# A change to a kernel

A Trainium2 kernel in raw Bass. Each change is traced through the code before it is run; then its result is given, and at the end why.

## The inputs

From the reference program:

~~~python
kernel_name = 'mk_xattn_seq_d2_seqx_r4_999e5a'
~~~

The reference program's inputs, by name, type and shape:

~~~text
x: float32 [1, 2048, 256]
ctx_768: float32 [1, 1601, 192]
L0_xattn_W_proj: float32 [192, 256]
L0_xattn_b_proj: float32 [256]
L0_xattn_g_state: float32 [256]
L0_xattn_beta_state: float32 [256]
L0_xattn_g_input: float32 [256]
L0_xattn_beta_input: float32 [256]
L0_xattn_g_out: float32 [256]
L0_xattn_beta_out: float32 [256]
L0_xattn_W_u: float32 [512, 256]
L0_xattn_b_u: float32 [256]
L0_xattn_W_r: float32 [512, 256]
L0_xattn_b_r: float32 [256]
L0_xattn_W_n: float32 [512, 256]
L0_xattn_b_n: float32 [256]
L1_xattn_ln1_g: float32 [256]
L1_xattn_ln1_b: float32 [256]
L1_xattn_ln2_g: float32 [256]
L1_xattn_ln2_b: float32 [256]
L1_xattn_ln3_g: float32 [256]
L1_xattn_ln3_b: float32 [256]
L1_xattn_sa_wq: float32 [256, 256]
L1_xattn_sa_bq: float32 [256]
L1_xattn_sa_wk: float32 [256, 256]
L1_xattn_sa_bk: float32 [256]
L1_xattn_sa_wv: float32 [256, 256]
L1_xattn_sa_bv: float32 [256]
L1_xattn_sa_wo: float32 [256, 256]
L1_xattn_sa_bo: float32 [256]
L1_xattn_ca_wq: float32 [256, 256]
L1_xattn_ca_bq: float32 [256]
L1_xattn_ca_wk: float32 [256, 192]
L1_xattn_ca_bk: float32 [256]
L1_xattn_ca_wv: float32 [256, 192]
L1_xattn_ca_bv: float32 [256]
L1_xattn_ca_wo: float32 [256, 256]
L1_xattn_ca_bo: float32 [256]
L1_xattn_mlp_w1: float32 [1024, 256]
L1_xattn_mlp_b1: float32 [1024]
L1_xattn_mlp_w2: float32 [256, 1024]
L1_xattn_mlp_b2: float32 [256]
~~~

## The kernel

This version passes the check below. Parts that the changes do not touch are left out, as marked.

~~~python
from contextlib import ExitStack
import numpy as np
import concourse.bass as bass
from concourse import mybir
F32 = mybir.dt.float32
BF16 = mybir.dt.bfloat16
I32 = mybir.dt.int32
ALU = mybir.AluOpType
ACT = mybir.ActivationFunctionType
AX = mybir.AxisListType.X
P = 128
T = 2048
L = 1601
D = 256
CTX = 192
KC = CTX // 2
TILES = T // P
CHUNK = 512
CHUNKS = T // CHUNK
TPC = CHUNK // P
LT = -(-L // P)
LLAST = L - (LT - 1) * P
HEADS, HD = 16, 16
GROUPS = 4
GH = HEADS // GROUPS
HID = 4 * D
SCALE = HD ** -0.5
SCALE0 = D ** -0.5
EPS = 1e-5
# ... lines 30 to 42 left out
ROWS0 = ["L0_xattn_b_proj", "L0_xattn_b_u", "L0_xattn_b_n", "L0_xattn_g_out", "L0_xattn_beta_out",
         "L1_xattn_ca_bv"]
ROWS1 = ["L1_xattn_sa_bv", "L1_xattn_sa_bo", "L1_xattn_ca_bo", "L1_xattn_mlp_b2"]
# ... lines 46 to 51 left out
class Map:
    def __init__(self, nc, start, end):
        self.nc, self.at, self.end = nc, start, end
    def region(self, nbytes):
        off = self.at
        self.at += -(-nbytes // 32) * 32
        assert self.at <= self.end, (self.at, self.end)
        return off
    def put(self, name, shape, dt, off):
        return self.nc.alloc_sbuf_tensor_at(name, shape, dt, offset=off)
    def new(self, name, shape, dt):
        size = 2 if dt == BF16 else 4
        return self.put(name, shape, dt, self.region(int(np.prod(shape[1:])) * size))
class Chain:
    def __init__(self, eng, sem):
        self.eng, self.sem, self.base, self.n = eng, sem, 0, 0
# ... lines 68 to 71 left out
def wait(eng, s, value):
    if not isinstance(value, int) or value > 0:
        eng.wait_ge(s, value)
def pieces(keys):
    return [(n, min(CHUNK, keys - n)) for n in range(0, keys, CHUNK)]
# ... lines 77 to 80 left out
def build(nc, ctx, d, out):
# ... lines 82 to 84 left out
    ident = m.new("ident", [P, P], F32)
# ... lines 86 to 89 left out
    X = m.new("X", [P, TILES, D], F32)
    small = m.new("small", [P, 256], F32)
# ... lines 92 to 94 left out
    oQST = m.region(HEADS * CHUNK * 2)
    oP = m.region(4 * 2 * CHUNK * 4)
    oON = m.region(GROUPS * CHUNK * 4 + 2 * CHUNK * 4)
    oREC = m.region(CHUNK * 4)
    oWOP = m.region(GROUPS * D * 4)
# ... lines 100 to 106 stand in the diff
    QST = m.put("QST", [P, HEADS, CHUNK], BF16, oQST)
    PX = m.put("PX", [P, 4, 2, CHUNK], F32, oP)
# ... lines 109 to 112 left out
    XH = m.put("XH", [P, TPC, D], F32, oXH)
    HC = m.put("HC", [P, 2, CHUNK], F32, oXH + TPC * D * 4)
# ... lines 115 to 126 stand in the diff
    ctxT = s.new("ctxT", [KC, 2, L], F32)
    tokF = s.new("tokF", [P, 2, L], F32)
    tokT = s.new("tokT", [P, LT, D], F32)
# ... lines 130 to 132 left out
    PT = s.new("PT", [P, LT, P], F32)
    rows0 = s.new("rows0", [P, len(ROWS0), D], F32)
    s = Map(nc, oQST, oP)
# ... lines 136 to 142 stand in the diff
    W0 = m.put("W0", [P, 3, 4, D], F32, oON)
    UZ = m.put("UZ", [P, D], F32, oREC)
    CZ = m.put("CZ", [P, D], F32, oREC + D * 4)
    CD = m.put("CD", [P, D], F32, oWOP)
    E1 = m.put("E1", [P, D], F32, oWOP + D * 4)
    E2 = m.put("E2", [P, D], F32, oWOP + 2 * D * 4)
    PS = ctx.enter_context(nc.psum_tensor("PS", [P, 8, CHUNK], F32))
# ... lines 150 to 154 left out
    def col(name, c=0):
        i = 2 * COLS.index(name) + c
        return cols[:, i:i + 1]
    def row(name):
        if name in ROWS0:
            return rows0[:, ROWS0.index(name), :]
# ... lines 161 to 175 stand in the diff
        mlp_taken out_ready flag_row flag wop g_q g_scores g_max g_rows g_split g_stored g_chain""".split()
    A = [{n: sem(f"{('self', 'cross')[a]}_{n}") for n in per} for a in range(2)]
    s_kst = [[sem(f"k_stack{a}_{g}") for g in range(GROUPS)] for a in range(2)]
    s_qst = [[sem(f"q_stack{a}_{g}") for g in range(GROUPS)] for a in range(2)]
    NKS = (TILES, LT)
    KEYS = (T, L)
# ... lines 182 to 194 stand in the diff
        for g in range(GROUPS):
            if g or c is not None:
# ... lines 197 to 204 left out
    def _(sp):
# ... lines 206 to 209 left out
        sp.dma_start(cols[:], d["cols"]).then_inc(S["const_loaded"], 16)
        for i in range(len(ROWS0)):
            sp.dma_start(rows0[:, i, :], d["rows0"][i, :].partition_broadcast(P)).then_inc(S["const_loaded"], 16)
# ... lines 213 to 220 left out
        sp.dma_start(X[:], d["x"].rearrange("(n p) d -> p n d", p=P)).then_inc(S["x_loaded"], 16)
# ... lines 222 to 227 left out
        with sp.Fori(1, TILES // 2) as k:
            for par in range(2):
                sp.wait_ge(S["l0_scores"], 2 * k - 1 + par)
                sp.dma_start(XT[:, par], d["xT"].rearrange("(c p) t -> p c t", p=P)
                             [:, :, bass.ds((2 * k + par) * P, P)]).then_inc(s_xt[par], 16)
        sp.wait_ge(S["wop_cleared"], 1)
        for j in range(GH):
            sp.dma_start(WOP[32 * j:32 * j + HD, :, :],
                         d["sawo"].rearrange("(g j d) n -> j d g n", g=GROUPS, j=GH)[j]) \
# ... lines 237 to 245 stand in the diff
                for b, part in enumerate(KBLOCK):
                    sp.dma_start(KST[a][b * HD:(b + 1) * HD, g * GH:(g + 1) * GH, 0:KEYS[a]],
                                 kd[a][part, g * GH * HD:(g + 1) * GH * HD, :]
                                 .rearrange("(j d) n -> d j n", j=GH)).then_inc(s_kst[a][g], 16)
            if a == 1:
                sp.wait_ge(A[0]["pv"], CHUNKS * GROUPS * NKS[0])
                sp.wait_ge(S["v_cross_stored"], 16)
                sp.dma_start(V[:, 0:LT].rearrange("p k h e -> p (k h e)"), vd).then_inc(S["v_cross_loaded"], 16)
                sp.dma_start(W2[:], d["w2T"].rearrange("(c p) n -> p c n", p=P)).then_inc(S["w2_loaded"], 16)
                sp.wait_ge(A[0]["y"], CHUNKS * TPC)
                for j in range(GH):
# ... lines 257 to 263 stand in the diff
                    sp.dma_start(QST[b * HD:(b + 1) * HD, g * GH:(g + 1) * GH, :],
                                 qd[a][part, g * GH * HD:(g + 1) * GH * HD, bass.ds(c * CHUNK, CHUNK)]
# ... lines 266 to 268 left out
            with sp.If(bounded < 1):
                with sp.Fori(0, CHUNKS) as c:
                    for g in range(GROUPS):
                        if g:
                            sp.wait_ge(A[a]["g_max"], (c * GROUPS + g) * GH * TPC)
# ... lines 274 to 277 left out
                sp.wait_ge(A[a]["g_stored"], 16 * CHUNKS)
            def load_stack(c, g, first):
                if not first:
                    sp.wait_ge(A[a]["scores"], ((c - 1) * steps + (g + 1) * NKS[a]) * 2)
                load_q(c, g, s_qst[a][g])
                sp.dma_start(QST[SROW:NROW, g * GH:(g + 1) * GH, :],
                             sd[a][:, g * GH:(g + 1) * GH, bass.ds(c * CHUNK, CHUNK)]).then_inc(s_qst[a][g], 16)
# ... lines 285 to 290 left out
    def _(gp):
        gp.memset(V[:], 0.0).then_inc(S["v_cleared"], 1)
        gp.wait_ge(S["v_cleared"], 1)
        gp.memset(V[:, :, :, HD:HD + 1], 1.0).then_inc(S["v_cleared"], 1)
        def store_parts(u, dst, n, w, mm):
# ... lines 296 to 302 stand in the diff
            gp.dma_start(sd[a][:, :, bass.ds(n, CHUNK)].rearrange("r h n -> h r n"), Rp[:]) \
                .then_inc(S["shift_stored"], 16)
# ... lines 305 to 313 stand in the diff
        for i in range(CHUNKS):
            for mm in range(2):
# ... lines 316 to 324 left out
        with gp.Fori(0, CHUNKS) as c:
            for tt in range(TPC):
                gp.wait_ge(A[1]["out_ready"], c * TPC + tt + 1)
                gp.sem_inc(S["pool_stepped"], 1)
                gp.dma_start(out[bass.ds((c * TPC + tt) * P, P), :], XH[:, tt, :]) \
                    .then_inc(S["out_stored"], 16)
        gp.wait_ge(S["out_stored"], 16 * TILES)
    @block.scalar
    def _(act):
        act.wait_ge(S["const_loaded"], 16 * (4 + len(ROWS0) + len(ROWS1)))
# ... lines 335 to 341 stand in the diff
                act.activation(PR[:], flat[:, 0:L], ACT.Exp, bias=sm(NEGM + par), scale=SCALE0,
                               accum_out=sm(SUM0 + par)).then_inc(S["l0_exp"], 1)
            if gates:
                act.wait_ge(S["l0_gates"], i - 1)
                wait(act, S["l0_rps"], i - 2)
                for c in range(2):
# ... lines 348 to 370 stand in the diff
            def gelu(q):
                act.wait_ge(at["unit_taken"], HID // P * (q + 1))
                act.activation(HIDT[:], HIDT[:], ACT.Gelu).then_inc(at["gelu"], 1)
            def chunk(c, first):
                for t in range(steps):
                    kr = key_rows(a, t % NK)
                    for half in range(2):
                        h = (c * steps + t) * 2 + half
                        act.wait_ge(at["scores"], h + 1)
                        if half == 0:
                            wait(act, at["pv"], c * steps + t - 1)
                        act.activation(PX[0:kr, (2 * t + half) % 4, :, :], PS[0:kr, 2 * half:2 * half + 2, :],
                                       ACT.Exp, scale=SCALE).then_inc(at["exp"], 1)
# ... lines 384 to 388 left out
            if a == 1:
                gelu(CHUNKS - 1)
# ... lines 391 to 405 stand in the diff
                    lhs = (WPJ[:, c, mm * P:(mm + 1) * P] if kind == "tokF" else
                           CAKV[:, 0, c, mm * P:(mm + 1) * P])
                    ins = pe.matmul(PS[:, bank, 0:w], lhs, ctxT[:, c, n:n + w], start=(c == 0), stop=(c == 1))
                else:
                    kr = key_rows(1, n)
                    rhs = WPJ[:, c, :] if kind == "tokT" else CAKV[:, 1, c, :]
# ... lines 412 to 426 stand in the diff
                for b, (n, w) in enumerate(pieces(L)):
                    for c in range(2):
# ... lines 429 to 442 stand in the diff
                                    start=(kt == 0), stop=(kt == LT - 1))
# ... lines 444 to 451 stand in the diff
                                  CF[:, par, c, :], start=(c == 0), stop=(c == 3))
                for c in range(4):
                    ins = pe.matmul(PS[:, 7, D:2 * D], CF[:, par, c, :], W0[:, 0, c, :],
                                    start=(c == 0), stop=(c == 3))
                ins.then_inc(S["l0_gates"], 1)
            if scores:
# ... lines 458 to 467 stand in the diff
                                           PR[:, kt * P:kt * P + kr], ident[:])
                    ins.then_inc(S["l0_pT"], 1)
# ... lines 470 to 476 stand in the diff
                ins.then_inc(S["l0_hatT"], 1)
            if gates:
                pe.wait_ge(S["l0_rps"], i - 1)
                for c in range(4):
                    ins = pe.matmul(PS[:, 6, 0:D], RPS[:, c, :] if c < 2 else CF[:, par, c, :],
# ... lines 482 to 497 stand in the diff
                                    start=(c == 0), stop=(c == 1))
                else:
# ... lines 500 to 510 stand in the diff
            steps = GROUPS * NK
            pe.wait_ge(at["flag_row"], 1)
# ... lines 513 to 518 left out
            with pe.If(bounded < 1):
                with pe.Fori(0, CHUNKS) as c:
                    for g in range(GROUPS):
                        pe.wait_ge(at["g_q"], 16 * len(QBLOCK) * (c * GROUPS + g + 1))
                        for j in range(GH):
                            for tt in range(TPC):
                                if g or j or tt:
                                    pe.wait_ge(at["g_max"], (c * GROUPS + g) * GH * TPC + j * TPC + tt)
# ... lines 527 to 538 left out
            def scores(c, t, half, first):
                h = (c * steps + t) * 2 + half
                g, kt = t // NK, t % NK
                kr = key_rows(a, kt)
# ... lines 543 to 550 left out
            def pv(c, t):
                g, kt = t // NK, t % NK
                kr = key_rows(a, kt)
# ... lines 554 to 635 left out
            for kind, at_steps in REST[a].items():
                for i in range(len(at_steps)):
                    piece(kind, i, CHUNKS - 1)
# ... lines 639 to 649 stand in the diff
                link(ve.scalar_tensor_tensor(out=b_, in0=a_, scalar=-0.5, in1=v, op0=ALU.mult, op1=ALU.mult))
                link(ve.scalar_tensor_tensor(out=y, in0=b_, scalar=1.5, in1=y, op0=ALU.add, op1=ALU.mult))
        def stats(src, i, link):
            ve.sem_inc(S["dve_stepped"], 1)
# ... lines 654 to 660 stand in the diff
            link(ve.tensor_copy(dst[1], tmp))
# ... lines 662 to 677 stand in the diff
                .then_inc(S["norms_taken"], 1)
            ve.wait_ge(S["norms_taken"], i + 1)
            if n == CHUNKS - 1:
                ch(ve.tensor_reduce(sm(KMT + a, 1, HEADS), sm(KM + 4 * a, 4, HEADS), AX, ALU.max))
                ch(ve.tensor_scalar(sm(NCF + a, 1, HEADS), sm(KMT + a, 1, HEADS), -1.0 / (2 * AMGM), None,
                                    ALU.mult))
        def q_norm(i, a, n, bank):
            ve.wait_ge(S["norms"], i + 1)
            ch(ve.tensor_scalar(R[:], PS[0:HEADS, bank, :], sm(NCF + a, 1, HEADS), -AMGM / 2,
                                ALU.mult, ALU.add))
            ve.tensor_reduce(small[0:HEADS, bass.ds(QM + n, 1)], PS[0:HEADS, bank, :], AX, ALU.max) \
                .then_inc(S["norms_taken"], 1)
            ve.wait_ge(S["norms_taken"], i + 1)
            wait(ve, S["shift_stored"], 16 * (i - 2 * CHUNKS))
# ... lines 692 to 778 stand in the diff
                    .then_inc(S["l0_candz"], 1)
                ve.wait_ge(S["l0_candz"], i - 1)
                ve.wait_ge(S["l0_cand"], i - 1)
                xt = X[:, bass.ds(i - 2, 1), :].rearrange("p o d -> p (o d)")
                ch(ve.tensor_tensor(E2[:], CD[:], xt, ALU.subtract))
                ch(ve.scalar_tensor_tensor(out=E2[:], in0=TU[:], scalar=1.0, in1=E2[:],
                                           op0=ALU.add, op1=ALU.mult))
# ... lines 786 to 803 stand in the diff
                ch.base, ch.n = before + (2 * k + par - 4) * per_tile, 0
                l0(2 * k + par, par, True, True, True, True)
                assert ch.n == per_tile, ch.n
# ... lines 807 to 831 stand in the diff
            ch(ve.tensor_reduce(sm(QMT, 1, HEADS), sm(QM, CHUNKS, HEADS), AX, ALU.max))
            ve.tensor_tensor(sm(TB + a, 1, HEADS), sm(QMT, 1, HEADS), sm(KMT + a, 1, HEADS), ALU.mult) \
# ... lines 834 to 857 left out
            def sums(c, g):
                u = c * GROUPS + g - 1
                par = (g - 1) % 2
# ... lines 861 to 870 left out
            def piece(kind, i, q):
                if kind in "yo":
                    xt = X[:, bass.ds(q * TPC + i, 1), :].rearrange("p o d -> p (o d)")
                if kind == "y":
                    ve.wait_ge(at["y"], q * TPC + i + 1)
                    ve.tensor_tensor(XH[:, i, :], PS[:, 7, 0:D], row(("L1_xattn_sa_bo", "L1_xattn_ca_bo")[a]),
                                     ALU.add).then_inc(at["y_taken"], 1)
                    ve.wait_ge(at["y_taken"], q * TPC + i + 1)
# ... lines 879 to 888 left out
                if kind == "h":
                    ln = ("L1_xattn_ln2_", "L1_xattn_ln3_")[a]
                    ve.wait_ge(at["hT"], 2 * q + i + 1)
                    ve.tensor_scalar(HC[:, i, :], PS[:, 7, :], col(ln + "g", i), col(ln + "b", i),
                                     ALU.mult, ALU.add).then_inc(at["hc"], 1)
# ... lines 894 to 900 stand in the diff
                if kind == "n":
                    q_norm(3 * CHUNKS + q, 1, q, 7)
                if kind == "m":
                    ve.wait_ge(at["unit"], HID // P * q + i + 1)
                    ve.tensor_scalar(HIDT[:, i, :], PS[:, 7, :], col("L1_xattn_mlp_b1", i), None, ALU.add) \
                        .then_inc(at["unit_taken"], 1)
                    ve.wait_ge(at["unit_taken"], HID // P * q + i + 1)
                if kind == "o":
                    ve.wait_ge(at["mlp"], q * TPC + i + 1)
                    ve.tensor_tensor(XH[:, i, :], PS[:, 7, 0:D], row("L1_xattn_mlp_b2"), ALU.add) \
                        .then_inc(at["mlp_taken"], 1)
                    ve.wait_ge(at["mlp_taken"], q * TPC + i + 1)
                    ve.tensor_tensor(XH[:, i, :], XH[:, i, :], xt, ALU.add).then_inc(at["out_ready"], 1)
                    ve.wait_ge(at["out_ready"], q * TPC + i + 1)
            def chunk(c, first):
# ... lines 916 to 922 left out
                if a == 1 and not first:
# ... lines 924 to 930 stand in the diff
                assert ch.n == per_chunk, ch.n
# ... lines 932 to 962 left out
    data.update(headsum=headsum, spread=spread, ident=_np.eye(P, dtype=_np.float32))
# ... lines 964 to 973 left out
~~~

## The check

Each version is built for the chip and then run in the instruction-level simulator with its race detector on. The run must end, and the outputs must be finite and agree with the reference within bounds. A version can fail by a data race, a semaphore race, a deadlock, NaN or inf, wrong values, a read of memory that it has not written, or a refusal by the build. The simulator fills memory that was never written with NaN and refuses most reads of bytes that still belong to an earlier tile.

## Change 1, to the kernel above

~~~diff
--- before.py
+++ after.py
@@ -100,7 +100,7 @@
     oXH = m.region(TPC * D * 4 + 2 * CHUNK * 4)
     Rp = m.new("Rp", [HEADS, 3, CHUNK], BF16)
     W1 = m.new("W1", [P, 2, HID], F32)
-    oSCR = m.region(HID // P * CHUNK * 4)
+    oSCR = m.region(10 * CHUNK * 4)
     stack = m.put("stack", [P, HEADS * T], BF16, oKST)
     KST = [stack[:, 0:HEADS * n].rearrange("p (h n) -> p h n", h=HEADS) for n in (T, L + 3)]
     V = m.put("V", [P, TILES, HEADS, 32], F32, oV)
@@ -115,12 +115,13 @@
     W2 = m.put("W2", [P, HID // P, D], F32, oKST + -(-HEADS * (L + 3) * 2 // 32) * 32)
     HIDT = m.put("HIDT", [P, HID // P, CHUNK], F32, oSCR)
     s = Map(nc, oSCR, m.at)
-    FQ = s.new("FQ", [P, CHUNK], F32)
+    FQ = s.new("FQ", [P, 2, CHUNK], F32)
     FR = s.new("FR", [P, CHUNK], F32)
     SQ = s.new("SQ", [P, 2, CHUNK], F32)
-    PARTS = s.new("PARTS", [P, 3, CHUNK], BF16)
+    PARTS = s.new("PARTS", [P, 2, 3, CHUNK], BF16)
     R = s.new("R", [HEADS, CHUNK], F32)
     CAWQ = s.new("CAWQ", [P, 2, D], F32)
+    XH1 = m.put("XH1", [P, 2, TPC, D], F32, oQST)
     hF = m.put("hF", [P, 2, T], F32, oP)
     SAW = m.put("SAW", [P, 3, 2, D], F32, oXH)
     s = Map(nc, oKST, oV)
@@ -136,7 +137,6 @@
     CF = s.new("CF", [P, 2, 4, P], F32)
     XT = s.new("XT", [P, 2, 2, P], F32)
     XHS = s.new("XHS", [P, 2, 2, D], F32)
-    XH1 = s.new("XH1", [P, 2, D], F32)
     RPS = s.new("RPS", [P, 2, P], F32)
     TR = s.new("TR", [P, 2, P], F32)
     TU = s.new("TU", [P, D], F32)
@@ -161,15 +161,16 @@
         return rows1[:, ROWS1.index(name), :]
     BRH, NEGM, NEGR, SUM0, RS0, STAT, AG, NVAR, NA, NB, NY, NI = 0, 2, 4, 6, 8, 10, 40, 50, 54, 58, 62, 66
     KM, KMT, NCF, QM, QMT, TB, FM, MX = 70, 80, 82, 84, 92, 94, 96, 128
+    AGX, NYX = 192, 224
     def sm(o, n=1, p=P):
         return small[0:p, o:o + n]
     names = """const_loaded x_loaded w0_loaded wproj_loaded ctx_loaded saw_loaded w1_loaded w2_loaded
         v_cleared ones_set half_bias dve_chain dve_stepped pool_stepped
-        ctx_unit ctx_unit_taken parts_ready parts_stored squares norms norms_taken shift_ready shift_stored
+        ctx_unit ctx_taken_act ctx_taken_dve parts_ready parts_stored0 parts_stored1 squares norms norms_taken shift_ready shift_stored
         v_cross_stored v_cross_loaded
-        l0_scores l0_negmax l0_exp l0_pT l0_pT_act l0_pT_dve l0_routed l0_hat l0_hatT l0_concat
-        l0_gates l0_rtanh l0_ubiased l0_utanh l0_rps l0_candps l0_candz l0_cand l0_x1hat l0_hT l0_hF
-        qkv_unit qkv_unit_taken wop_cleared out_stored""".split()
+        l0_scores l0_negmax l0_exp l0_pT l0_pT_taken l0_routed l0_hat l0_hatT l0_concat
+        l0_gates l0_rtanh l0_ubiased l0_utanh l0_rps l0_candps l0_candz l0_cand l0_x1
+        ln1_hat ln1_T ln1_taken qkv_unit v_unit_taken wop_cleared out_stored""".split()
     S = {n: sem(n) for n in names}
     s_xt = [sem(f"xt_loaded{i}") for i in range(2)]
     per = """scores exp pv heads sums normed y y_taken hat hT hc unit unit_taken gelu mlp
@@ -182,13 +183,45 @@
     def key_rows(a, kt):
         return min(P, KEYS[a] - kt * P)
     CK, SK, SQU, CQ = 0, 2 * CHUNKS, 4 * CHUNKS, 6 * CHUNKS
-    units1 = ([("tokF", n, w, mm) for n, w in pieces(L) for mm in range(2)]
-              + [("tokT", kt, 0, 0) for kt in range(LT)]
-              + [("k", n, w, mm) for n, w in pieces(L) for mm in range(2)]
-              + [("v", kt, 0, 0) for kt in range(LT)])
-    units3 = ([("k", n, w, mm) for n, w in pieces(T) for mm in range(2)]
-              + [("q", n, w, mm) for n, w in pieces(T) for mm in range(2)]
-              + [("v", kt, 0, 0) for kt in range(TILES)])
+    def numbered(entries):
+        out, u = [], 0
+        for e in entries:
+            out.append((None if e[0] in ("norm", "T") else u,) + e)
+            u += e[0] not in ("norm", "T")
+        return out
+    pcs = pieces(L)
+    stage1 = ([("tokF", n, w, mm) for n, w in pcs for mm in range(2)] + [("tokT", kt, 0, 0) for kt in range(LT)])
+    for i, (n, w) in enumerate(pcs):
+        stage1 += [("k", n, w, mm) for mm in range(2)]
+        stage1 += [("v", kt, 0, 0) for kt in range(LT * i // len(pcs), LT * (i + 1) // len(pcs))]
+        stage1 += [("norm", i, w, 0)]
+    stage1 = numbered(stage1)
+    stage3 = [("T", 0, 0, 0)]
+    for n in range(CHUNKS):
+        if n + 1 < CHUNKS:
+            stage3 += [("T", n + 1, 0, 0)]
+        stage3 += [("k", n * CHUNK, CHUNK, mm) for mm in range(2)]
+        stage3 += [("v", kt, 0, 0) for kt in range(n * TPC, (n + 1) * TPC)]
+        stage3 += [("norm", CHUNKS + n, CHUNK, 0)]
+    for n in range(CHUNKS):
+        stage3 += [("q", n * CHUNK, CHUNK, mm) for mm in range(2)]
+        if n:
+            stage3 += [("norm", 2 * CHUNKS + n - 1, CHUNK, 0)]
+    stage3 += [("norm", 3 * CHUNKS - 1, CHUNK, 0)]
+    stage3 = numbered(stage3)
+    def taken(plan, u, before):
+        kinds = [e[1] for e in plan if e[0] is not None]
+        kind = kinds[u]
+        if kind in ("k", "q"):
+            return S["squares"], before + sum(k in ("k", "q") for k in kinds[:u + 1])
+        if kind == "tokF":
+            return S["ctx_taken_act"], kinds[:u + 1].count("tokF")
+        if before:
+            return S["v_unit_taken"], kinds[:u + 1].count("v")
+        return S["ctx_taken_dve"], sum(k in ("tokT", "v") for k in kinds[:u + 1])
+    def wait_parts_stored(eng, units):
+        for mm in range(2):
+            eng.wait_ge(S[f"parts_stored{mm}"], 8 * units)
     def events(a, c):
         NK = NKS[a]
         ev = {t: [] for t in range(GROUPS * NK)}
@@ -237,9 +270,9 @@
                 .then_inc(A[0]["wop"], 16)
         for a in range(2):
             steps = GROUPS * NKS[a]
-            sp.wait_ge(S["parts_stored"], 16 * (SK if a else SQU))
+            wait_parts_stored(sp, SK if a else SQU)
             if a == 0:
-                sp.wait_ge(S["l0_hF"], TILES)
+                sp.wait_ge(S["l0_x1"], TILES)
             else:
                 sp.wait_ge(A[0]["scores"], 2 * CHUNKS * GROUPS * NKS[0])
             for g in range(GROUPS):
@@ -257,7 +290,7 @@
                     sp.dma_start(WOP[32 * j:32 * j + HD, :, :],
                                  d["cawo"].rearrange("(g j d) n -> j d g n", g=GROUPS, j=GH)[j]) \
                         .then_inc(A[1]["wop"], 16)
-            sp.wait_ge(S["parts_stored"], 16 * (CQ + 2 * CHUNKS * a))
+            wait_parts_stored(sp, CQ + 2 * CHUNKS * a)
             sp.wait_ge(S["shift_stored"], 16 * CHUNKS * (a + 1))
             def load_q(c, g, s_to):
                 for b, part in enumerate(QBLOCK):
@@ -296,7 +329,7 @@
             gp.wait_ge(S["parts_ready"], u + 1)
             gp.sem_inc(S["pool_stepped"], 1)
             gp.dma_start(dst[:, mm * P:(mm + 1) * P, bass.ds(n, w)].rearrange("r p n -> p r n"),
-                         PARTS[:, :, 0:w]).then_inc(S["parts_stored"], 16)
+                         PARTS[:, mm, :, 0:w]).then_inc(S[f"parts_stored{mm}"], 16)
         def store_shift(i, a, n):
             gp.wait_ge(S["shift_ready"], i + 1)
             gp.sem_inc(S["pool_stepped"], 1)
@@ -305,9 +338,9 @@
         for i, (n, w) in enumerate(pieces(L)):
             for mm in range(2):
                 store_parts(CK + 2 * i + mm, kd[1], n, w, mm)
-        gp.wait_ge(S["ctx_unit_taken"], len(units1))
+        gp.wait_ge(S["ctx_taken_dve"], 2 * LT)
         gp.dma_start(vd, V[:, 0:LT].rearrange("p k h e -> p (k h e)")).then_inc(S["v_cross_stored"], 16)
-        gp.wait_ge(S["l0_hF"], TILES)
+        gp.wait_ge(S["l0_x1"], TILES)
         gp.memset(WOP[:], 0.0).then_inc(S["wop_cleared"], 1)
         gp.wait_ge(S["wop_cleared"], 1)
         gp.memset(stack[SROW:NROW, :].bitcast(F32), ONES2).then_inc(S["ones_set"], 1)
@@ -335,7 +368,24 @@
         for c in range(2):
             act.mul(sm(BRH + c), col("L0_xattn_b_r", c), 0.5).then_inc(S["half_bias"], 1)
         act.wait_ge(S["half_bias"], 2)
-        def l0(i, par, exp, gates, tail):
+        def split(u, bank, w, mm, bias):
+            wait(act, S["parts_ready"], u - 1)
+            wait(act, S[f"parts_stored{mm}"], 16 * (u // 2))
+            wait(act, S["norms"], u // 2)
+            act.activation(FQ[:, mm, 0:w], PS[:, bank, 0:w], ACT.Identity, bias=bias)
+            act.activation(PARTS[:, mm, 0, 0:w], PS[:, bank, 0:w], ACT.Identity, bias=bias)
+            act.activation(SQ[:, mm, 0:w], PS[:, bank, 0:w], ACT.Square, bias=bias).then_inc(S["squares"], 1)
+        split_unit = CK
+        for u, kind, n, w, mm in stage1:
+            if kind == "tokF":
+                act.wait_ge(S["ctx_unit"], u + 1)
+                act.activation(tokF[:, mm, n:n + w], PS[:, u % 4, 0:w], ACT.Identity,
+                               bias=col("L0_xattn_b_proj", mm)).then_inc(S["ctx_taken_act"], 1)
+            if kind == "k":
+                act.wait_ge(S["ctx_unit"], u + 1)
+                split(split_unit, u % 4, w, mm, col("L1_xattn_ca_bk", mm))
+                split_unit += 1
+        def l0(i, par, exp, routed, gates):
             if exp:
                 act.wait_ge(S["l0_negmax"], i + 1)
                 wait(act, S["l0_pT"], 4 * i)
@@ -348,23 +398,45 @@
                     ins = act.activation(TR[:, c, :], PS[:, 7, c * P:(c + 1) * P], ACT.Tanh,
                                          bias=sm(BRH + c), scale=0.5)
                 ins.then_inc(S["l0_rtanh"], 1)
+            if exp:
+                for k in range(4):
+                    act.wait_ge(S["l0_pT"], 4 * i + k + 1)
+                    if k < 3:
+                        act.copy(PT[:, 4 * k:4 * k + 4, :].rearrange("p k q -> p (k q)"), PS[:, 4 + k % 2, :]) \
+                            .then_inc(S["l0_pT_taken"], 1)
+                    else:
+                        act.copy(PT[0:LLAST, LT - 1, :], PS[0:LLAST, 5, 0:P]).then_inc(S["l0_pT_taken"], 1)
+            if routed:
+                act.wait_ge(S["l0_hatT"], i)
+                for k, (g_, b_) in enumerate(2 * [("L0_xattn_g_state", "L0_xattn_beta_state")]
+                                             + 2 * [("L0_xattn_g_input", "L0_xattn_beta_input")]):
+                    ins = act.activation(CF[:, 1 - par, k, :], PS[:, 4, k * P:(k + 1) * P], ACT.Identity,
+                                         scale=col(g_, k % 2), bias=col(b_, k % 2))
+                ins.then_inc(S["l0_concat"], 1)
+            if gates:
                 act.wait_ge(S["l0_ubiased"], i - 1)
                 act.activation(TU[:], UZ[:], ACT.Tanh, scale=0.5).then_inc(S["l0_utanh"], 1)
-            if exp:
-                for k in (0, 2):
-                    act.wait_ge(S["l0_pT"], 4 * i + k + 1)
-                    act.copy(PT[:, 4 * k:4 * k + 4, :].rearrange("p k q -> p (k q)"), PS[:, 4, :]) \
-                        .then_inc(S["l0_pT_act"], 1)
-            if gates:
                 act.wait_ge(S["l0_candz"], i - 1)
                 act.activation(CD[:], CZ[:], ACT.Tanh).then_inc(S["l0_cand"], 1)
         for i in range(4):
-            l0(i, i % 2, True, i >= 2, False)
+            l0(i, i % 2, True, i >= 1, i >= 2)
         with act.Fori(2, TILES // 2) as k:
             for par in range(2):
-                l0(2 * k + par, par, True, True, False)
+                l0(2 * k + par, par, True, True, True)
         for i in range(TILES, TILES + 2):
-            l0(i, i % 2, False, True, True)
+            l0(i, i % 2, False, i < TILES + 1, True)
+        split_unit = SK
+        for u, kind, n, w, mm in stage3:
+            if kind == "T":
+                act.wait_ge(S["ln1_T"], n + 1)
+                for c in range(2):
+                    ins = act.activation(hF[:, c, n * CHUNK:(n + 1) * CHUNK], PS[:, 4 + c, :], ACT.Identity,
+                                         scale=col("L1_xattn_ln1_g", c), bias=col("L1_xattn_ln1_b", c))
+                ins.then_inc(S["ln1_taken"], 1)
+            if kind in ("k", "q"):
+                act.wait_ge(S["qkv_unit"], u + 1)
+                split(split_unit, u % 4, w, mm, col("L1_xattn_sa_b" + kind, mm))
+                split_unit += 1
         for a in range(2):
             NK, at = NKS[a], A[a]
             steps = GROUPS * NK
@@ -391,15 +463,22 @@
     @block.tensor
     def _(pe):
         def norm(i, w, bank):
-            pe.wait_ge(S["squares"], i + 1)
+            pe.wait_ge(S["squares"], 2 * (i + 1))
             for mm in range(2):
                 ins = pe.matmul(PS[0:HEADS, bank, 0:w], headsum[:, mm, :], SQ[:, mm, 0:w],
                                 start=(mm == 0), stop=(mm == 1))
             ins.then_inc(S["norms"], 1)
         pe.wait_ge(S["ctx_loaded"], 16)
         pe.wait_ge(S["wproj_loaded"], 48)
-        for u, (kind, n, w, mm) in enumerate(units1):
-            wait(pe, S["ctx_unit_taken"], u - 3)
+        for u, kind, n, w, mm in stage1:
+            if kind == "norm":
+                if n == 0:
+                    pe.wait_ge(S["const_loaded"], 16 * (4 + len(ROWS0) + len(ROWS1)))
+                wait(pe, S["norms_taken"], n)
+                norm(n, w, 6)
+                continue
+            if u >= 4:
+                pe.wait_ge(*taken(stage1, u - 4, 0))
             bank = u % 4
             for c in range(2):
                 if kind in ("tokF", "k"):
@@ -412,15 +491,12 @@
                     ins = pe.matmul(PS[0:kr, bank, 0:D], ctxT[:, c, n * P:n * P + kr], rhs,
                                     start=(c == 0), stop=(c == 1))
             ins.then_inc(S["ctx_unit"], 1)
-            if kind == "k" and mm == 1:
-                if u == units1.index(("k", 0, CHUNK, 1)):
-                    pe.wait_ge(S["const_loaded"], 16 * (4 + len(ROWS0) + len(ROWS1)))
-                wait(pe, S["norms_taken"], n // CHUNK)
-                norm(n // CHUNK, w, 6)
-        pe.wait_ge(S["ctx_unit_taken"], len(units1))
+        pe.wait_ge(S["ctx_taken_act"], 2 * len(pcs))
+        pe.wait_ge(S["ctx_taken_dve"], 2 * LT)
+        pe.wait_ge(S["squares"], SK)
         pe.wait_ge(S["norms_taken"], CHUNKS)
         pe.wait_ge(S["w0_loaded"], 48)
-        def l0(i, par, turn, scores, routed, gates, h):
+        def l0(i, par, turn, scores, routed, gates):
             if scores:
                 pe.wait_ge(s_xt[par], 16 * (turn + 1))
                 wait(pe, S["l0_exp"], i)
@@ -429,14 +505,9 @@
                         ins = pe.matmul(PS[:, b, 0:w], XT[:, par, c, :], tokF[:, c, n:n + w],
                                         start=(c == 0), stop=(c == 1))
                 ins.then_inc(S["l0_scores"], 1)
-            if h:
-                pe.wait_ge(S["l0_x1hat"], i - 2)
-                for c in range(2):
-                    ins = pe.transpose(PS[:, 7, c * P:(c + 1) * P], XH1[:, 1 - par, c * P:(c + 1) * P], ident[:])
-                ins.then_inc(S["l0_hT"], 1)
             if routed:
-                pe.wait_ge(S["l0_pT_act"], 2 * i)
-                pe.wait_ge(S["l0_pT_dve"], 2 * i)
+                pe.wait_ge(S["l0_pT_taken"], 4 * i)
+                wait(pe, S["l0_candz"], i - 2)
                 for kt in range(LT):
                     kr = key_rows(1, kt)
                     ins = pe.matmul(PS[:, 6, 0:D], PT[0:kr, kt, :], tokT[0:kr, kt, :],
@@ -444,8 +515,7 @@
                 ins.then_inc(S["l0_routed"], 1)
             if gates:
                 pe.wait_ge(S["l0_concat"], i - 1)
-                if h:
-                    pe.wait_ge(S["l0_hF"], i - 2)
+                wait(pe, S["l0_rps"], i - 2)
                 for mm in range(2):
                     for c in range(4):
                         pe.matmul(PS[:, 7, mm * P:(mm + 1) * P], W0[:, 1, c, mm * P:(mm + 1) * P],
@@ -458,10 +528,7 @@
                 pe.wait_ge(S["l0_exp"], i + 1)
                 for k in range(4):
                     if k >= 2:
-                        if k == 2:
-                            pe.wait_ge(S["l0_pT_act"], 2 * i + 1)
-                        else:
-                            pe.wait_ge(S["l0_pT_dve"], 2 * i + 1)
+                        pe.wait_ge(S["l0_pT_taken"], 4 * i + k - 1)
                     for kt in range(4 * k, min(4 * k + 4, LT)):
                         kr = key_rows(1, kt)
                         ins = pe.transpose(PS[0:kr, 4 + k % 2, (kt % 4) * P:(kt % 4 + 1) * P],
@@ -470,7 +537,7 @@
             if routed:
                 pe.wait_ge(S["l0_hat"], i)
                 if scores:
-                    pe.wait_ge(S["l0_pT_act"], 2 * i + 2)
+                    pe.wait_ge(S["l0_pT_taken"], 4 * i + 3)
                 for k in range(4):
                     ins = pe.transpose(PS[:, 4, k * P:(k + 1) * P],
                                        XHS[:, 1 - par, k // 2, (k % 2) * P:(k % 2 + 1) * P], ident[:])
@@ -482,16 +549,32 @@
                                     W0[:, 2, c, :], start=(c == 0), stop=(c == 3))
                 ins.then_inc(S["l0_candps"], 1)
         for i in range(4):
-            l0(i, i % 2, i // 2, True, i >= 1, i >= 2, i >= 3)
+            l0(i, i % 2, i // 2, True, i >= 1, i >= 2)
         with pe.Fori(2, TILES // 2) as k:
             for par in range(2):
-                l0(2 * k + par, par, k, True, True, True, True)
-        for i in range(TILES, TILES + 3):
-            l0(i, i % 2, 0, False, i < TILES + 1, i < TILES + 2, True)
-        pe.wait_ge(S["l0_hF"], TILES)
+                l0(2 * k + par, par, k, True, True, True)
+        for i in range(TILES, TILES + 2):
+            l0(i, i % 2, 0, False, i < TILES + 1, True)
+        pe.wait_ge(S["l0_cand"], TILES)
         pe.wait_ge(S["saw_loaded"], 64)
-        for u, (kind, n, w, mm) in enumerate(units3):
-            wait(pe, S["qkv_unit_taken"], u - 3)
+        for u, kind, n, w, mm in stage3:
+            if kind == "T":
+                pe.wait_ge(S["ln1_hat"], n + 1)
+                wait(pe, S["ln1_taken"], n)
+                for c in range(2):
+                    for tt in range(TPC):
+                        ins = pe.transpose(PS[:, 4 + c, tt * P:(tt + 1) * P],
+                                           XH1[:, n % 2, tt, c * P:(c + 1) * P], ident[:])
+                ins.then_inc(S["ln1_T"], 1)
+                continue
+            if kind == "norm":
+                pe.wait_ge(S["norms_taken"], n)
+                norm(n, w, 6)
+                continue
+            if u >= 4:
+                pe.wait_ge(*taken(stage3, u - 4, SK))
+            if kind == "k":
+                pe.wait_ge(S["ln1_taken"], n // CHUNK + 1)
             for c in range(2):
                 if kind == "v":
                     ins = pe.matmul(PS[:, u % 4, 0:D], hF[:, c, n * P:(n + 1) * P], SAW[:, 2, c, :],
@@ -500,11 +583,8 @@
                     ins = pe.matmul(PS[:, u % 4, :], SAW[:, "qk".index(kind), c, mm * P:(mm + 1) * P],
                                     hF[:, c, n:n + w], start=(c == 0), stop=(c == 1))
             ins.then_inc(S["qkv_unit"], 1)
-            if kind != "v" and mm == 1:
-                i = CHUNKS * (1 + "kq".index(kind)) + n // CHUNK
-                pe.wait_ge(S["norms_taken"], i)
-                norm(i, w, 6)
-        pe.wait_ge(S["qkv_unit_taken"], len(units3))
+        pe.wait_ge(S["squares"], CQ)
+        pe.wait_ge(S["v_unit_taken"], TILES)
         pe.wait_ge(S["ones_set"], 1)
         for a in range(2):
             NK, at = NKS[a], A[a]
@@ -639,11 +719,14 @@
     @block.vector
     def _(ve):
         ch = Chain(ve, S["dve_chain"])
-        def rsqrt(n, link):
-            v, a_, b_, y = sm(NVAR, n), sm(NA, n), sm(NB, n), sm(NY, n)
-            link(ve.tensor_scalar(v, v, EPS, None, ALU.add))
-            link(ve.tensor_scalar(sm(NI, n).bitcast(I32), v.bitcast(I32), 1, None, ALU.logical_shift_right))
-            link(ve.tensor_scalar(y.bitcast(I32), sm(NI, n).bitcast(I32), -1.0, float(0x5f3759df),
+        def rsqrt(n, link, i=0, ag=None, y=None, tmp=None):
+            y = sm(NY + i, n) if y is None else y
+            v, a_, b_, bits = (sm(o, n) for o in tmp or (NVAR, NA, NB, NI))
+            ag = AG + 2 * i if ag is None else ag
+            var = sm(ag, 2 * n).rearrange("p (n two) -> p n two", two=2)[:, :, 1:2].rearrange("p n o -> p (n o)")
+            link(ve.tensor_scalar(v, var, EPS, None, ALU.add))
+            link(ve.tensor_scalar(bits.bitcast(I32), v.bitcast(I32), 1, None, ALU.logical_shift_right))
+            link(ve.tensor_scalar(y.bitcast(I32), bits.bitcast(I32), -1.0, float(0x5f3759df),
                                   ALU.mult, ALU.add))
             for _ in range(3):
                 link(ve.tensor_tensor(a_, y, y, ALU.mult))
@@ -654,7 +737,6 @@
             link(ve.bn_stats(sm(STAT + 6 * i, 6), src))
             ve.sem_inc(S["dve_stepped"], 1)
             link(ve.bn_aggr(sm(AG + 2 * i, 2), sm(STAT + 6 * i, 6)))
-            link(ve.tensor_copy(sm(NVAR + i), sm(AG + 2 * i + 1)))
         def three(dst, src, tmp, link):
             link(ve.tensor_copy(dst[0], src))
             link(ve.tensor_tensor(tmp, src, dst[0], ALU.subtract))
@@ -662,16 +744,19 @@
             return ve.tensor_tensor(dst[2], tmp, dst[1], ALU.subtract)
         def parts(i, w, mm):
             u = 2 * i + mm
-            wait(ve, S["parts_stored"], 16 * u)
-            three([PARTS[:, r, 0:w] for r in range(3)], FQ[:, 0:w], FR[:, 0:w], ch) \
+            wait(ve, S[f"parts_stored{mm}"], 16 * i)
+            three([PARTS[:, mm, r, 0:w] for r in range(3)], FQ[:, mm, 0:w], FR[:, 0:w], ch) \
                 .then_inc(S["parts_ready"], 1)
             ve.wait_ge(S["parts_ready"], u + 1)
-            ins = ve.tensor_tensor(SQ[:, mm, 0:w], FQ[:, 0:w], FQ[:, 0:w], ALU.mult)
-            if mm == 0:
-                ch(ins)
-            else:
-                ins.then_inc(S["squares"], 1)
-                ve.wait_ge(S["squares"], i + 1)
+            ve.tensor_tensor(SQ[:, mm, 0:w], FQ[:, mm, 0:w], FQ[:, mm, 0:w], ALU.mult).then_inc(S["squares"], 1)
+            ve.wait_ge(S["squares"], u + 1)
+        def lower_parts(u, w, mm):
+            ve.wait_ge(S["squares"], u + 1)
+            hi, mid, lo = (PARTS[:, mm, r, 0:w] for r in range(3))
+            ch(ve.tensor_tensor(FR[:, 0:w], FQ[:, mm, 0:w], hi, ALU.subtract))
+            ch(ve.tensor_copy(mid, FR[:, 0:w]))
+            ve.tensor_tensor(lo, FR[:, 0:w], mid, ALU.subtract).then_inc(S["parts_ready"], 1)
+            ve.wait_ge(S["parts_ready"], u + 1)
         def k_norm(i, a, n, w):
             ve.wait_ge(S["norms"], i + 1)
             ve.tensor_reduce(sm(KM + 4 * a + n, 1, HEADS), PS[0:HEADS, 6, 0:w], AX, ALU.max) \
@@ -692,87 +777,71 @@
             three([Rp[:, r, :] for r in range(3)], R[:], FR[0:HEADS, :], ch).then_inc(S["shift_ready"], 1)
             ve.wait_ge(S["shift_ready"], i - 2 * CHUNKS + 1)
         ve.wait_ge(S["const_loaded"], 16 * (4 + len(ROWS0) + len(ROWS1)))
-        for u, (kind, n, w, mm) in enumerate(units1):
-            ve.wait_ge(S["ctx_unit"], u + 1)
-            bank = u % 4
-            if kind == "tokF":
-                ve.tensor_scalar(tokF[:, mm, n:n + w], PS[:, bank, 0:w], col("L0_xattn_b_proj", mm), None,
-                                 ALU.add).then_inc(S["ctx_unit_taken"], 1)
-                ve.wait_ge(S["ctx_unit_taken"], u + 1)
-            elif kind == "tokT":
+        split_unit, took = CK, 0
+        for u, kind, n, w, mm in stage1:
+            if kind == "norm":
+                k_norm(n, 1, n, w)
+            if kind == "k":
+                lower_parts(split_unit, w, mm)
+                split_unit += 1
+            if kind in ("tokT", "v"):
+                ve.wait_ge(S["ctx_unit"], u + 1)
                 kr = key_rows(1, n)
-                ve.tensor_tensor(tokT[0:kr, n, :], PS[0:kr, bank, 0:D], row("L0_xattn_b_proj")[0:kr],
-                                 ALU.add).then_inc(S["ctx_unit_taken"], 1)
-                ve.wait_ge(S["ctx_unit_taken"], u + 1)
-            elif kind == "v":
-                kr = key_rows(1, n)
-                if n == 0:
-                    ve.wait_ge(S["v_cleared"], 2)
-                ve.tensor_tensor(V[0:kr, n, :, 0:HD],
-                                 PS[0:kr, bank, 0:D].rearrange("p (h e) -> p h e", h=HEADS),
-                                 row("L1_xattn_ca_bv")[0:kr].rearrange("p (h e) -> p h e", h=HEADS),
-                                 ALU.add).then_inc(S["ctx_unit_taken"], 1)
-                ve.wait_ge(S["ctx_unit_taken"], u + 1)
-            else:
-                ve.tensor_scalar(FQ[:, 0:w], PS[:, bank, 0:w], col("L1_xattn_ca_bk", mm), None, ALU.add) \
-                    .then_inc(S["ctx_unit_taken"], 1)
-                ve.wait_ge(S["ctx_unit_taken"], u + 1)
-                parts(CK // 2 + n // CHUNK, w, mm)
-                if mm == 1:
-                    k_norm(n // CHUNK, 1, n // CHUNK, w)
-        ve.wait_ge(S["ctx_unit_taken"], len(units1))
+                if kind == "tokT":
+                    ve.tensor_tensor(tokT[0:kr, n, :], PS[0:kr, u % 4, 0:D], row("L0_xattn_b_proj")[0:kr],
+                                     ALU.add).then_inc(S["ctx_taken_dve"], 1)
+                else:
+                    if n == 0:
+                        ve.wait_ge(S["v_cleared"], 2)
+                    ve.tensor_tensor(V[0:kr, n, :, 0:HD],
+                                     PS[0:kr, u % 4, 0:D].rearrange("p (h e) -> p h e", h=HEADS),
+                                     row("L1_xattn_ca_bv")[0:kr].rearrange("p (h e) -> p h e", h=HEADS),
+                                     ALU.add).then_inc(S["ctx_taken_dve"], 1)
+                took += 1
+        ve.wait_ge(S["ctx_taken_dve"], took)
         ve.wait_ge(S["x_loaded"], 16)
-        def l0(i, par, scores, routed, gates, h):
+        for i in range(TILES):
+            ins = ve.bn_stats(sm(96 + 6 * i, 6), X[:, i, :])
+        ch(ins)
+        for i in range(TILES):
+            ins = ve.bn_aggr(sm(AGX + 2 * i, 2), sm(96 + 6 * i, 6))
+        ch(ins)
+        rsqrt(TILES, ch, ag=AGX, y=sm(NYX, TILES), tmp=(128, 144, 160, 176))
+        def l0(i, par, scores, routed, gates, finish):
             if scores:
                 ve.wait_ge(S["l0_scores"], i + 1)
                 ch(ve.tensor_reduce(sm(NEGR + par), flat[:, 0:L], AX, ALU.max, negate=True))
                 ve.tensor_scalar(sm(NEGM + par), sm(NEGR + par), SCALE0, None, ALU.mult) \
                     .then_inc(S["l0_negmax"], 1)
                 ve.wait_ge(S["l0_negmax"], i + 1)
-            if h:
-                ve.wait_ge(S["l0_hT"], i - 2)
-                for c in range(2):
-                    ins = ve.tensor_scalar(hF[:, c, bass.ds((i - 3) * P, P)], PS[:, 7, c * P:(c + 1) * P],
-                                           col("L1_xattn_ln1_g", c), col("L1_xattn_ln1_b", c),
-                                           ALU.mult, ALU.add)
-                ins.then_inc(S["l0_hF"], 1)
-                ve.wait_ge(S["l0_hF"], i - 2)
             if routed:
                 ve.wait_ge(S["l0_routed"], i)
                 ch(ve.reciprocal(sm(RS0), sm(SUM0 + 1 - par)))
                 ch(ve.tensor_scalar(E1[:], PS[:, 6, 0:D], sm(RS0), None, ALU.mult))
-                xt = X[:, bass.ds(i - 1, 1), :].rearrange("p o d -> p (o d)")
-                stats(xt, 0, ch)
                 stats(E1[:], 1, ch)
-                rsqrt(2, ch)
-                ve.tensor_scalar(XHS[:, 1 - par, 0, :], xt, sm(AG), sm(NY), ALU.subtract, ALU.mult)
-                ve.tensor_scalar(XHS[:, 1 - par, 1, :], E1[:], sm(AG + 2), sm(NY + 1), ALU.subtract,
-                                 ALU.mult).then_inc(S["l0_hat"], 1)
+            if routed or finish:
+                rsqrt(routed + finish, ch, i=0 if finish else 1)
+            if routed:
+                ve.tensor_scalar(XHS[:, 1 - par, 1, :], E1[:], sm(AG + 2), sm(NY + 1), ALU.subtract, ALU.mult)
+                ve.tensor_scalar(XHS[:, 1 - par, 0, :], X[:, bass.ds(i - 1, 1), :].rearrange("p o d -> p (o d)"),
+                                 small[:, bass.ds(AGX + 2 * (i - 1), 1)], small[:, bass.ds(NYX + i - 1, 1)],
+                                 ALU.subtract, ALU.mult).then_inc(S["l0_hat"], 1)
                 ve.wait_ge(S["l0_hat"], i)
             if gates:
-                ve.wait_ge(S["l0_rtanh"], i - 1)
+                ve.wait_ge(S["l0_gates"], i - 1)
                 ve.tensor_tensor(UZ[:], PS[:, 7, D:2 * D], row("L0_xattn_b_u"), ALU.add) \
                     .then_inc(S["l0_ubiased"], 1)
                 ve.wait_ge(S["l0_ubiased"], i - 1)
+                ve.wait_ge(S["l0_rtanh"], i - 1)
                 ch(ve.tensor_scalar(RPS[:], TR[:], 0.5, 0.5, ALU.mult, ALU.add))
                 ve.tensor_tensor(RPS[:], RPS[:], CF[:, par, 0:2, :], ALU.mult).then_inc(S["l0_rps"], 1)
                 ve.wait_ge(S["l0_rps"], i - 1)
-            if scores:
-                ve.wait_ge(S["l0_pT"], 4 * i + 2)
-                ve.tensor_copy(PT[:, 4:8, :].rearrange("p k q -> p (k q)"), PS[:, 5, :]) \
-                    .then_inc(S["l0_pT_dve"], 1)
-                ve.wait_ge(S["l0_pT_dve"], 2 * i + 1)
-                ve.wait_ge(S["l0_pT"], 4 * i + 4)
-                ve.tensor_copy(PT[0:LLAST, LT - 1, :], PS[0:LLAST, 5, 0:P]).then_inc(S["l0_pT_dve"], 1)
-                ve.wait_ge(S["l0_pT_dve"], 2 * i + 2)
-            if routed:
-                ve.wait_ge(S["l0_hatT"], i)
-                for k, (g_, b_) in enumerate(2 * [("L0_xattn_g_state", "L0_xattn_beta_state")]
-                                             + 2 * [("L0_xattn_g_input", "L0_xattn_beta_input")]):
-                    ins = ve.tensor_scalar(CF[:, 1 - par, k, :], PS[:, 4, k * P:(k + 1) * P],
-                                           col(g_, k % 2), col(b_, k % 2), ALU.mult, ALU.add)
-                ins.then_inc(S["l0_concat"], 1)
-                ve.wait_ge(S["l0_concat"], i)
+            if finish:
+                xt = X[:, bass.ds(i - 3, 1), :].rearrange("p o d -> p (o d)")
+                ch(ve.tensor_scalar(E2[:], E2[:], sm(AG), sm(NY), ALU.subtract, ALU.mult))
+                ch(ve.tensor_tensor(E2[:], E2[:], row("L0_xattn_g_out"), ALU.mult))
+                ve.tensor_tensor(xt, E2[:], row("L0_xattn_beta_out"), ALU.add).then_inc(S["l0_x1"], 1)
+                ve.wait_ge(S["l0_x1"], i - 2)
             if gates:
                 ve.wait_ge(S["l0_candps"], i - 1)
                 ve.tensor_tensor(CZ[:], PS[:, 6, 0:D], row("L0_xattn_b_n"), ALU.add) \
@@ -786,18 +855,9 @@
                 ch(ve.scalar_tensor_tensor(out=E2[:], in0=E2[:], scalar=0.5, in1=xt,
                                            op0=ALU.mult, op1=ALU.add))
                 stats(E2[:], 0, ch)
-                rsqrt(1, ch)
-                ch(ve.tensor_scalar(E2[:], E2[:], sm(AG), sm(NY), ALU.subtract, ALU.mult))
-                ch(ve.tensor_tensor(E2[:], E2[:], row("L0_xattn_g_out"), ALU.mult))
-                ch(ve.tensor_tensor(xt, E2[:], row("L0_xattn_beta_out"), ALU.add))
-                stats(xt, 0, ch)
-                rsqrt(1, ch)
-                ve.tensor_scalar(XH1[:, par, :], xt, sm(AG), sm(NY), ALU.subtract, ALU.mult) \
-                    .then_inc(S["l0_x1hat"], 1)
-                ve.wait_ge(S["l0_x1hat"], i - 1)
         for i in range(4):
             l0(i, i % 2, True, i >= 1, i >= 2, i >= 3)
-        per_tile = 58
+        per_tile = 25
         before = ch.n
         with ve.Fori(2, TILES // 2) as k:
             for par in range(2):
@@ -807,25 +867,39 @@
         ch.base, ch.n = 0, before + (TILES - 4) * per_tile
         for i in range(TILES, TILES + 3):
             l0(i, i % 2, False, i < TILES + 1, i < TILES + 2, True)
-        for u, (kind, n, w, mm) in enumerate(units3):
-            ve.wait_ge(S["qkv_unit"], u + 1)
+        def ln1(n):
+            for tt in range(TPC):
+                ins = ve.bn_stats(sm(STAT + 6 * tt, 6), X[:, n * TPC + tt, :])
+            ch(ins)
+            for tt in range(TPC):
+                ins = ve.bn_aggr(sm(AG + 2 * tt, 2), sm(STAT + 6 * tt, 6))
+            ch(ins)
+            rsqrt(TPC, ch)
+            wait(ve, S["ln1_T"], n - 1)
+            for tt in range(TPC):
+                ins = ve.tensor_scalar(XH1[:, n % 2, tt, :], X[:, n * TPC + tt, :], sm(AG + 2 * tt), sm(NY + tt),
+                                       ALU.subtract, ALU.mult)
+            ins.then_inc(S["ln1_hat"], 1)
+            ve.wait_ge(S["ln1_hat"], n + 1)
+        split_unit = SK
+        for u, kind, n, w, mm in stage3:
+            if kind == "T":
+                ln1(n)
+            if kind == "norm" and n < 2 * CHUNKS:
+                k_norm(n, 0, n - CHUNKS, w)
+            elif kind == "norm":
+                q_norm(n, 0, n - 2 * CHUNKS, 6)
             if kind == "v":
+                ve.wait_ge(S["qkv_unit"], u + 1)
                 if n == 0:
                     ve.wait_ge(S["v_cross_stored"], 16)
                 ve.tensor_tensor(V[:, n, :, 0:HD],
                                  PS[:, u % 4, 0:D].rearrange("p (h e) -> p h e", h=HEADS),
                                  row("L1_xattn_sa_bv").rearrange("p (h e) -> p h e", h=HEADS),
-                                 ALU.add).then_inc(S["qkv_unit_taken"], 1)
-                ve.wait_ge(S["qkv_unit_taken"], u + 1)
-                continue
-            ve.tensor_scalar(FQ[:], PS[:, u % 4, :], col("L1_xattn_sa_b" + kind, mm), None, ALU.add) \
-                .then_inc(S["qkv_unit_taken"], 1)
-            ve.wait_ge(S["qkv_unit_taken"], u + 1)
-            parts((SK if kind == "k" else SQU) // 2 + n // CHUNK, w, mm)
-            if mm == 1 and kind == "k":
-                k_norm(CHUNKS + n // CHUNK, 0, n // CHUNK, w)
-            elif mm == 1:
-                q_norm(2 * CHUNKS + n // CHUNK, 0, n // CHUNK, 6)
+                                 ALU.add).then_inc(S["v_unit_taken"], 1)
+            if kind in ("k", "q"):
+                lower_parts(split_unit, w, mm)
+                split_unit += 1
         for a in range(2):
             NK, at = NKS[a], A[a]
             ve.wait_ge(S["norms_taken"], (3 + a) * CHUNKS)
@@ -894,7 +968,7 @@
                     ve.wait_ge(at["hc"], 2 * q + i + 1)
                 if kind == "u":
                     ve.wait_ge(at["unit"], 2 * q + i + 1)
-                    ve.tensor_scalar(FQ[:], PS[:, 7, :], col("L1_xattn_ca_bq", i), None, ALU.add) \
+                    ve.tensor_scalar(FQ[:, i, :], PS[:, 7, :], col("L1_xattn_ca_bq", i), None, ALU.add) \
                         .then_inc(at["unit_taken"], 1)
                     ve.wait_ge(at["unit_taken"], 2 * q + i + 1)
                     parts(CQ // 2 + q, CHUNK, i)
@@ -924,7 +998,7 @@
                     ve.wait_ge(S["out_stored"], 16 * TPC * c)
             chunk(0, True)
             before = ch.n
-            per_chunk = (43, 32)[a]
+            per_chunk = (38, 28)[a]
             with ve.Fori(1, CHUNKS) as c:
                 ch.base, ch.n = before + (c - 1) * per_chunk, 0
                 chunk(c, False)
~~~

### Trace

1. Inventory, in diff order.
   - SBUF: oSCR 16384→20480 B. FQ and PARTS gain an mm slot. XH1 becomes [P,2,4,256] at oQST. New columns AGX 192, NYX 224.
   - Semaphores: ctx_taken_act/dve, parts_stored0/1, l0_pT_taken, l0_x1, ln1_*, v_unit_taken. `squares` now counts units.
   - Plans: stage1 and stage3 interleave units, norms and "T".
   - SP/Pool: waits renamed.
   - ACT: `split`, tokF, all PT copies, CF and hF.
   - PE: ln1 transposes leave l0 for banks 4/5.
   - DVE: strided variance in `rsqrt`, `lower_parts`, early X statistics, delayed `finish`, `ln1`. per_tile 25, per_chunk 38/28.

2. Space. FQ 4096 + FR 2048 + SQ 4096 + PARTS 6144 + R 2048 + CAWQ 2048 = 20480, exactly the region. HIDT takes 16384. XH1 takes 8192 of QST's 16384. The map total cannot be formed, because several regions are left out. Growth is 4096 B.

3. Do the small columns collide? Statistics fill 96..191, aggregates 192..223, and y 224..239. The temporaries 128..191 reuse statistics only after `ch(ins)` behind bn_aggr. In ln1, STAT 10..33, AG 40..47 and NVAR/NA/NB/NY/NI 50..69 stay below KM=70. FM and MX serve later phases.
   The variance view has step 2 and a trailing size-1 dimension merged by `"p n o -> p (n o)"`. The elements are describable as [2,n]; no printed line shows a refusal.

4. `split(u)` reuse. For u=0 and 1 nothing is waited for. At u=2, mm=0: parts_ready≥1 (unit 0's FQ and hi read), parts_stored0≥16 and norms≥1 cover FQ, PARTS and SQ. At u=18: parts_ready≥17, parts_stored0≥144, norms≥9, again exactly the previous same-mm user. `squares` rides on the third activation; ScalarE is strict FIFO, so FQ and hi are complete too. `lower_parts` waits u+1 and chains FR→mid→lo.

5. Can the delayed q norm deadlock? PE issues q0,q0,q1,q1, then norm 8. ACT's q1 split needs norms≥9. PE's q1 units wait only for v14 and v15, which DVE takes before norm 7. Norm 8 needs squares≥18 (q0) and norms_taken≥8, both available. DVE's q1 `lower_parts` then follows ACT. For q2, ACT needs norm 9, which needs norms_taken≥9 from q_norm 8, placed after q1's lower parts. Last, norm 11 follows q3. Pool's shift 0 store waits for DVE at that same point, while q1 needs only q0's stores, already issued. No cycle.

6. Stage 1: chunk 0 is k,k,v0..v2,norm 0. Bank u%4 is freed by `taken(u-4)`: tokF by ctx_taken_act, k by squares, tokT/v by ctx_taken_dve. Totals are 8, 8 and 26, matching PE's closing waits. The V store waits for 2*LT=26. Norm bank 6 is guarded by `wait(pe, S["norms_taken"], n)`.

7. l0 PSUM. Bank 4 holds transpose groups 0 and 2, then hatT after pT_taken≥4i+3. The next tile's group 0 follows PE's `l0_concat` wait. Bank 5's group 1 follows pT_taken≥4i. Bank 6: routed waits l0_candz≥i-2, and candps follows l0_rps, issued by DVE after E1 was read. Bank 7: gates wait l0_rps≥i-2, after both previous reads. All hold.

8. Moved wait: DVE now reads PS[:,7,D:2D] after `l0_gates`, while ACT's Tanh reads PS[:,7,0:2P] after the same semaphore. `l0_rtanh` comes only after the UZ read. Is that a fault? Both are reads of disjoint columns, so no data race. The Trainium skill's PSUM page says silicon collides on such read-read pairs too. Whether the simulator's detector counts two reads is not printed. This stays open as a B risk.

9. l0 ordering. ACT at i: exp, rtanh, four copies, concat, utanh, cand. DVE at i: negmax, hat, ubiased, rps, finish, candz. PE at i: scores, routed, gates, transposes, hatT, candps. The copies need transposes, which need exp; hatT needs `l0_hat`; candps needs rps. Each producer stands ahead of its waiter.
   CF[1-par] is rewritten after l0_hatT i, behind PE's previous candps, itself behind DVE's RPS read. UZ is rewritten after DVE's `l0_cand` wait, which ACT signals after utanh. SUM0 reaches DVE through exp, pT and routed.

10. Delayed finish. At i=3 routed uses AG+2, and AG+0 holds tile 0's E2 statistics from i=2; `rsqrt(2)` does both. At i=2 it is one with i=1, reading AG+2 and writing NY+1. At i=18 it is one with i=0, and l0_x1 becomes 16. X[i-3] is written before E2 is overwritten; gates read X[i-2] and routed X[i-1], both still original, so early statistics are valid.

11. Chain counts. One rsqrt gives 3+9=12. Per tile: 1 score, 2 routed, 2 stats, 12, finish 2, RPS 1, candidate 3, stats 2: 25. Per chunk for a=0: 43 minus four copies minus the mm=0 square link = 38. For a=1: 32-4=28. The asserts agree with the printed lines.

12. XH1 overlays CF, XT and part of XHS. DVE writes after l0, having waited l0_candps 16, behind all PE reads. ln1: XH1[0] at n=2 waits ln1_T≥1. PE's T(n) waits ln1_hat n+1 and ln1_taken n; k(n) waits ln1_taken n+1. T1 precedes k0 on all three engines. hF is fully written before any q. SP's QST load follows q stores, later than all transposes.

13. l0_x1≥16 replaces l0_hF for Pool's WOP and stack memsets. The final increment sits on the last reader of E2 and rows0, and PE's tokT/PT reads precede it. KST also waits 128 on each parts semaphore.

14. Later `parts` by DVE: unit 24+2q+mm waits parts_stored{mm}≥16*(12+q), then adds to `squares`, where ACT stopped at 24, already awaited by DVE. SP's 8*(24+8a) gives 192 and 256 per slot; norm's 2*(i+1) matches. One store per slot is in flight, so no count mixes.

15. Weighing: no certain fault was found. The riskiest new byte access is XH1 over CF/XHS, closed by `ve.wait_ge(S["l0_candps"], i - 1)`. What remains is bank 7's co-read (B), then the strided view or the unseen space total (H). The forecast is a pass.

Verdict before the run: it passes the check (chance of passing: 70 in 100).

### Result

The version failed with a data race.

~~~text
PsumBankConflict: PSUM bank conflict (core 0): DVE READ(PS) and the earlier Activation READ(PS) both use PSUM bank 7, partitions 0-31, and nothing orders them: the earlier instruction is Activation instruction #51 and engine DVE is only synchronized with Activation instructions through #48.
Prior Instruction I-1051 : ACT Activation out=[dt.float32@TR_92_set+128:[[256, 128], [1, 128]]] in=[dt.float32@PS_set+3712:[[4096, 128], [1, 128]], dt.float32@small_55_set+1:[[256, 128], [1, 1]], 0.5, 0] func=ActivationFunctionType.Tanh  update:S[l0_rtanh]++1
Current Instruction I-9445 : DVE TensorTensor wait:S[l0_gates]>=1 out=[dt.float32@UZ_95_set:[[256, 128], [1, 256]]] in=[dt.float32@PS_set+3840:[[4096, 128], [1, 256]], dt.float32@rows0_87_set+256:[[1536, 128], [1, 256]]] op=AluOpType.add  update:S[l0_ubiased]++1
~~~

## Trying a fix

Step 8 found this fault: the message's Activation #51 is its `l0_rtanh` Tanh in bank 7, and DVE I-9445 is the `UZ` read waiting only for `S[l0_gates]>=1`. The repair must order DVE after that Tanh, by restoring the `l0_rtanh` wait first.

~~~diff
--- before.py
+++ after.py
@@ -829,9 +829,8 @@
                 ve.wait_ge(S["l0_hat"], i)
             if gates:
-                ve.wait_ge(S["l0_gates"], i - 1)
+                ve.wait_ge(S["l0_rtanh"], i - 1)
                 ve.tensor_tensor(UZ[:], PS[:, 7, D:2 * D], row("L0_xattn_b_u"), ALU.add) \
                     .then_inc(S["l0_ubiased"], 1)
                 ve.wait_ge(S["l0_ubiased"], i - 1)
-                ve.wait_ge(S["l0_rtanh"], i - 1)
                 ch(ve.tensor_scalar(RPS[:], TR[:], 0.5, 0.5, ALU.mult, ALU.add))
                 ve.tensor_tensor(RPS[:], RPS[:], CF[:, par, 0:2, :], ALU.mult).then_inc(S["l0_rps"], 1)
~~~

The second Tanh increments `l0_rtanh` after both ACT reads of bank 7, and ACT itself waited for `l0_gates`, so DVE's read follows the gates matmuls too. ACT issues these Tanhs before its PT copies and needs only `l0_gates` and the previous `l0_rps`, so no wait cycle forms. No chain count or space changes. The remaining risk is a fault later than this first stop, chiefly the reused XH1 bytes or the stage 3 order. Chance of passing: 82 in 100.

The patched version passed the check.

The run confirms that with the `l0_rtanh` wait ahead of the UZ add the check passes; the patched version was not run on a chip. It cures the fault and gives up the overlap of the add with ACT's two Tanhs. The forecast's "needs only `l0_gates` and the previous `l0_rps`" is false: in `l0`, exp's waits for `l0_negmax` and `l0_pT` stand ahead of them while scores run.

## Why change 1 failed

The deciding rule is the one on the Trainium skill's PSUM page: no two engines may access one bank and quadrant at the same time, reads against reads and disjoint columns included. Before the change, `ve.wait_ge(S["l0_rtanh"], i - 1)` ahead of the UZ add protected these lines. On trn2 the failing version could raise `PSUM_COLLISION` and return wrong data when the reads overlap; that was not run.

The trace in hindsight. Step 8 found the exact pair, then left it open because "Whether the simulator's detector counts two reads is not printed", and step 15 forecast a pass. The check lists a race detector, and the PSUM page gives the rule for two reads, so the pair had to count as a fault.

The moved wait, in its old place, also ordered PE's bank 7 writes ahead of the add and ACT's TR writes ahead of the RPS step. The change kept those two orders and dropped only the one between the two readers of bank 7. Step 8's "no data race" for disjoint columns is also wrong, since the unit is bank and quadrant.

Step 7 closed bank 7 with "All hold" by checking only PE's writes against readers, not the two readers against each other.

Step 15's remaining H risk did not occur: the message names generated instructions, and the patched version, which keeps the strided variance view and the same allocations, passed. Step 11's counts (25, 38, 28) recount correctly, and the patched version keeps them.

To carry over. When a change moves or weakens a wait before any engine's access to PSUM, check every other engine's access to that bank and quadrant, reads at disjoint columns included. Each such pair needs an order between its two accesses, in this kernel given by one wait or by a chain of waits.
